# A change to a kernel

A Trainium2 kernel in raw Bass. Each change is traced through the code before it is run; then its result is given, and at the end why.

## The inputs

From the reference program:

~~~python
kernel_name = 'mk_audio_tower_d1_tok_audfeat512_r4_e2ca60'
~~~

The reference program's inputs, by name, type and shape:

~~~text
x: float32 [32, 750, 32]
L0_tok_W: float32 [128, 512]
L0_tok_b: float32 [128]
L0_attn_init_states: float32 [4, 64]
L0_attn_A: float32 [64, 64]
L0_attn_B: float32 [128, 256]
L0_attn_C: float32 [256, 128]
L0_attn_D: float32 [128, 128]
L0_ffn_gate_w: float32 [8, 128]
L0_ffn_biases: float32 [8]
L0_ffn_w1: float32 [8, 128, 256]
L0_ffn_w3: float32 [8, 128, 256]
L0_ffn_w2: float32 [8, 256, 128]
L0_ffn_sw1: float32 [128, 256]
L0_ffn_sw3: float32 [128, 256]
L0_ffn_sw2: float32 [256, 128]
~~~

## The kernel

This version passes the check below. Parts that the changes do not touch are left out, as marked.

~~~python
import math
from contextlib import ExitStack
import concourse.bass as bass
from concourse import mybir
F32 = mybir.dt.float32
BF16 = mybir.dt.bfloat16
I32 = mybir.dt.int32
U32 = mybir.dt.uint32
ALU = mybir.AluOpType
ACT = mybir.ActivationFunctionType
AX_X = mybir.AxisListType.X
P = 128
RING = 4
class Tile:
    def __init__(self, rnd, j, ring=RING):
        self.index = j if isinstance(rnd, int) else rnd * ring + j
        self.slot = j % ring
        self.turn = rnd + j // ring
        self.static = isinstance(rnd, int)
def wait_for(eng, sem, count):
    if isinstance(count, int) and count <= 0:
        return
    eng.wait_ge(sem, count)
def audio_tower_kernel(nc, x, tok_w, tok_b, init_states, a_mat, b_mat, c_mat, d_mat, gate_w, gate_b,
                       w1, w3, w2, sw1, sw3, sw2, out):
    B, T, F = x.shape
    D, PF = tok_w.shape
    HEADS, DH = init_states.shape
    E, _, HID = w1.shape
    STRIDE = PF // F // 2
    CH = STRIDE * F
    L = (T - 2 * STRIDE) // STRIDE + 1
    STEPS = P // B
    TILES = L // STEPS
    NH = CH // P
    NPAIR = HEADS * DH // P
    REGION = 1 << (TILES * P + 2 * P - 1).bit_length()
    RTILES = REGION // P
    RW = P + 4
    XR = 16
    WORD = 8
    NT = 2 * TILES + E - 1
    TOKENS = TILES * P
    PAD_RADIX = 1 << (TOKENS).bit_length()
    COLS = -(-(NT + 2) // WORD) * WORD
    EARLY = TILES * 12 // 23
    SPANS = [(n * EARLY // 4, (n + 1) * EARLY // 4) for n in range(4)] + [(EARLY, EARLY + 4), (EARLY + 4, EARLY + 8), (EARLY + 8, TILES)]
    assert D == P and B * STEPS == P and TILES * STEPS == L and CH == NH * P and NPAIR * P == HEADS * DH
    E2 = math.exp(2.0)
    EPS = 1e-5
    with ExitStack() as ctx:
        def sb(name, shape, dt=F32):
            return ctx.enter_context(nc.sbuf_tensor(name, shape, dt))
        def ps(name, shape, dt=F32):
            return ctx.enter_context(nc.psum_tensor(name, shape, dt))
        def sem(name):
            return ctx.enter_context(nc.semaphore(name))
        ident = sb("ident", [P, P])
# ... lines 59 to 61 left out
        w_raw = sb("w_raw", [P, PF])
        w_turned = sb("w_turned", [P, PF])
        wT = sb("wT", [P, 2 * NH, P])
        tok_b_bc = sb("tok_b_bc", [P, D])
        gate_b_bc = sb("gate_b_bc", [P, E])
        ad = sb("ad", [P, P])
        adT = sb("adT", [P, P])
        a2d = sb("a2d", [P, P])
        b_sb = sb("b_sb", [P, NPAIR, P])
        bT = sb("bT", [P, NPAIR, P])
        ba = sb("ba", [P, NPAIR, P])
        c_sb = sb("c_sb", [P, NPAIR, D])
        d_sb = sb("d_sb", [P, D])
        gate_raw = sb("gate_raw", [E, D])
        gateT = sb("gateT", [P, E])
        x0 = sb("x0", [P, NPAIR])
        xin = sb("xin", [P, L + 1, CH // STEPS])
        xT = sb("xT", [P, NH, (L + 1) * B])
        u = sb("u", [P, RING, D])
        uT = sb("uT", [P, RING, B + P])
        XT = sb("XT", [P, RING, NPAIR, P])
        xs = sb("xs", [P, NPAIR * P])
        xsT = sb("xsT", [P, NPAIR, P])
        send = sb("send", [P, TILES, 2, RW])
        tag_all = sb("tag_all", [P, TILES, 2], I32)
# ... lines 87 to 107 left out
        oh = sb("oh", [P, E], BF16)
        base = sb("base", [P, E])
        ranked = sb("ranked", [P, E])
        junk = sb("junk", [P, 2, E])
# ... lines 112 to 145 left out
        yin = xin[:, 0:L, :].rearrange("p (k j c) f -> p k j (c f)", k=TILES, j=2)
        rows_bank = ps("rows_bank", [P, 512])
        tok_ps = ps("tok_ps", [P, 512])
        uT_ps = ps("uT_ps", [P, 512])
        V_ps = ps("V_ps", [P, NPAIR, 256])
        xtok_ps = ps("xtok_ps", [P, 512])
        xsT_ps = ps("xsT_ps", [P, NPAIR, 256])
        y_ps = ps("y_ps", [P, 512])
        n_ps = ps("n_ps", [P, 512])
        up_ps = (tok_ps, y_ps)
        down_ps = (uT_ps, n_ps)
        rows_ps = (xtok_ps, rows_bank)
        hidT_ps = (V_ps[:, :, :].rearrange("p a b -> p (a b)"), xsT_ps[:, :, :].rearrange("p a b -> p (a b)"))
        shared_up_ps = hidT_ps
        shared_down_ps = rows_ps
        V = V_ps[:, :, 0:P]
        XSP = xsT_ps[:, :, 0:P]
        routed = nc.dram_tensor("routed", [E * REGION + P, RW], F32, kind="Internal").ap()
        results = nc.dram_tensor("results", [2 * TOKENS, D], F32, kind="Internal").ap()
        names = ("waits_passed w_loaded w_turned tok_b_loaded small_loaded late_loaded table_warm consts_made ad_zeroed "
                 "set_done set_copied set_vec "
                 "tok_done uT_done even_done odd_done xtok_done xsT_done y_done nT_done gate_done rank_done "
                 "xT_ready uT_copied even_copied odd_copied xsT_copied nT_copied std1_ready std2_ready "
                 "h_ready stats1_ready mom1_ready inv1_ready u_ready rowmax_ready rowinv_ready xs_ready "
                 "h2_ready stats2_ready mom2_ready inv2_ready xn_ready shift2_ready "
                 "biased_ready scores_read top_ready topi_ready pick_ready oh_ready "
                 "ranked_ready rank_read pickrank_ready slots_ready out_stored "
                 "ffn_loaded spare_padded pads_ready padded tables_made table_ready sig_ready prob_ready "
                 "sup_done sact_ready shid_ready sout_done sadded up_done act_ready hid_ready w_placed out_done yo_ready "
                 "xgT_done xgT_copied mid_ready fin_ready").split()
        S = type("S", (), {n: sem(n) for n in names})
        sent_back = [sem(f"sent_back{i}") for i in range(XR)]
        xg_loaded = [sem(f"xg_loaded{i}") for i in range(XR)]
        yin_loaded = {span: sem(f"yin_loaded{span[0]}") for span in SPANS}
        X_GROUPS = [(0, 5), (5, 9), (9, 13), (13, 17)] + [(n, min(n + 16, L + 1)) for n in range(17, L + 1, 16)]
        x_loaded = [sem(f"x_loaded{i}") for i in range(len(X_GROUPS))]
        scattered = [sem(f"scattered{i}") for i in range(RING)]
        by_quarter = x[:, 0:(L + 1) * STRIDE, :].rearrange("b (n g s) f -> g b n (s f)", g=STEPS, s=NH)
        CONSTS = 18
        ROW_RADIX = RTILES * E
        TOWER_LOOP = (RING, 2, 5, 2)
        block = ctx.enter_context(nc.Block())
        def run_steps(eng, step, last, loop=TOWER_LOOP, start=0):
            ring, first, end, shift = loop
            for s in range(start, first * ring + shift):
                step(0, s)
            with eng.Fori(first, end) as rnd:
                for s in range(shift, shift + ring):
                    step(rnd, s)
            for s in range(end * ring + shift, last + 1):
                step(0, s)
        def unrolled_steps(step, first, last):
            for s in range(first, last + 1):
                step(0, s)
        def wait_alone(eng, sem, count):
            wait_for(eng, sem, count)
            if not isinstance(count, int):
                eng.sem_inc(S.waits_passed, 1)
        def tile(rnd, s, lag, tiles=TILES, ring=RING):
            if isinstance(rnd, int) and not 0 <= s - lag < tiles:
                return None
            return Tile(rnd, s - lag, ring)
        def load_word(eng, w):
            return eng.value_load(expert_words[0:1, w:w + 1], min_val=0, max_val=E ** WORD - 1)
        def expert(k, in_words):
            return in_words[(k + 2) // WORD] // E ** ((k + 2) % WORD) % E
        def store_tile(eng, k):
            eng.dma_start(out.rearrange("b (k c) d -> k c b d", c=STEPS)[k], h2_all[:, k, :]).then_inc(S.out_stored, 16)
        @block.sync
        def _(sp):
            def load(group):
                n0, n1 = X_GROUPS[group]
                for g in range(STEPS):
                    sp.dma_start(xin[g * B:(g + 1) * B, n0:n1, :], by_quarter[g, :, n0:n1, :]).then_inc(x_loaded[group], 16)
            load(0)
            sp.dma_start(w_raw[:], tok_w).then_inc(S.w_loaded, 16)
            load(1)
            sp.dma_start(tok_b_bc[:], tok_b.unsqueeze(0).to_broadcast([P, D])).then_inc(S.tok_b_loaded, 16)
            load(2)
            sp.wait_ge(S.ad_zeroed, 1)
            for hp in range(2):
                sp.dma_start(ad[hp * DH:(hp + 1) * DH, hp * DH:(hp + 1) * DH], a_mat).then_inc(S.small_loaded, 16)
            sp.dma_start(b_sb[:, :, :], b_mat.rearrange("d (q m) -> d q m", q=NPAIR)).then_inc(S.small_loaded, 16)
            sp.dma_start(gate_raw[:], gate_w).then_inc(S.small_loaded, 16)
            sp.dma_start(x0[:], init_states.rearrange("h d -> (h d)").rearrange("(q p) -> p q", p=P), allow_slow_non_contiguous=True).then_inc(S.small_loaded, 16)
            load(3)
            sp.dma_start(gate_b_bc[:], gate_b.unsqueeze(0).to_broadcast([P, E])).then_inc(S.late_loaded, 16)
            sp.dma_start(c_sb[:, :, :], c_mat.rearrange("(q p) d -> p q d", p=P)).then_inc(S.late_loaded, 16)
            sp.dma_start(d_sb[:], d_mat).then_inc(S.late_loaded, 16)
            for group in range(4, len(X_GROUPS)):
                load(group)
            sp.dma_start(sw13[:, 0, :], sw1).then_inc(S.ffn_loaded, 16)
            sp.dma_start(sw13[:, 1, :], sw3).then_inc(S.ffn_loaded, 16)
            sp.dma_start(sw2_sb[:, :, :], sw2.rearrange("(q p) d -> p q d", p=P)).then_inc(S.ffn_loaded, 16)
            sp.dma_start(w_all[:, :, 0:HID], w1.rearrange("e p h -> p e h")).then_inc(S.ffn_loaded, 16)
            sp.dma_start(w_all[:, :, HID:2 * HID], w3.rearrange("e p h -> p e h")).then_inc(S.ffn_loaded, 16)
            for q in range(2):
                sp.dma_start(w_all[:, :, 2 * HID + q * D:2 * HID + (q + 1) * D], w2[:, q * P:(q + 1) * P, :].rearrange("e p d -> p e d")).then_inc(S.ffn_loaded, 16)
            sp.wait_ge(S.consts_made, CONSTS)
            sp.dma_start(routed[E * REGION - P:E * REGION, :], pad_row[:]).then_inc(S.spare_padded, 16)
            sp.wait_ge(S.pads_ready, 1)
# ... lines 247 to 270 left out
            for k0, k1 in SPANS:
                sp.dma_start(yin[:, k0:k1, :, :], by_tile[:, k0:k1, :, :]).then_inc(yin_loaded[k0, k1], 16)
            for k in range(TILES):
                sp.wait_ge(S.fin_ready, k + 1)
                store_tile(sp, k)
            sp.wait_ge(S.out_stored, 16 * TILES)
        @block.gpsimd
        def _(pool):
            pool.memset(ad[:], 0.0).then_inc(S.ad_zeroed, 1)
            pool.memset(ident[:], 0.0).then_inc(S.consts_made, 1)
            pool.memset(tri[:], 1.0).then_inc(S.consts_made, 1)
            pool.memset(ones[:], 1.0).then_inc(S.consts_made, 1)
            pool.iota(iota8[:], [[1, E]], base=0, channel_multiplier=0, allow_small_or_imprecise_dtypes=True).then_inc(S.consts_made, 1)
            pool.iota(base[:], [[REGION, E]], base=0, channel_multiplier=0, allow_small_or_imprecise_dtypes=True).then_inc(S.consts_made, 1)
            pool.memset(uT[:, 0, 0:B], 0.0).then_inc(S.consts_made, 1)
            pool.memset(XT[:, RING - 1, :, :], 0.0).then_inc(S.consts_made, 1)
            pool.iota(tag_all[:, :, :], [[2 * P, TILES], [1, 2]], base=0, channel_multiplier=2).then_inc(S.consts_made, 1)
            pool.iota(tile_no[:], [[1, COLS]], base=-2, channel_multiplier=0, allow_small_or_imprecise_dtypes=True).then_inc(S.consts_made, 1)
            pool.iota(region_at[:], [[REGION, E]], base=0, channel_multiplier=0, allow_small_or_imprecise_dtypes=True).then_inc(S.consts_made, 1)
            pool.memset(upto[:, :, :], 1.0).then_inc(S.consts_made, 1)
            pool.memset(pad_row[:], 0.0).then_inc(S.consts_made, 1)
            pool.memset(send[:, :, :, D:RW].rearrange("p t j a -> p (t j) a"), 0.0).then_inc(S.consts_made, 1)
            pool.wait_ge(S.consts_made, 13)
            pool.iota(pad_row[:, D:D + 1].bitcast(I32), [[0, 1]], base=2 * TOKENS, channel_multiplier=0).then_inc(S.consts_made, 1)
            pool.tensor_copy(send[:, :, :, D:D + 1].bitcast(I32).rearrange("p t j a -> p t (j a)"), tag_all[:, :, :]).then_inc(S.consts_made, 1)
            pool.affine_select(out=upto[:, :, :], in_=upto[:, :, :], compare_op=ALU.is_ge, fill=0.0, base=0,
                               pattern=[[1, E], [-1, E]], channel_multiplier=0).then_inc(S.consts_made, 1)
            pool.affine_select(out=ident[:], in_=ident[:], compare_op=ALU.not_equal, fill=1.0, base=0,
                               pattern=[[-1, P]], channel_multiplier=1).then_inc(S.consts_made, 1)
            pool.affine_select(out=tri[:], in_=tri[:], compare_op=ALU.is_gt, fill=0.0, base=0,
                               pattern=[[1, P]], channel_multiplier=-1).then_inc(S.consts_made, 1)
            for k in range(TILES):
                pool.wait_ge(S.xn_ready, k + 1)
                pool.wait_ge(S.slots_ready, k + 1)
                for j in range(2):
                    pool.indirect_dma_start(out=routed, out_offset=bass.IndirectOffsetOnAxis(ap=slot_all[:, k, j:j + 1], axis=0),
                                            in_=send[:, k, j, :], in_offset=None).then_inc(scattered[k % RING], 16)
            for k in range(NT):
                pool.wait_ge(S.yo_ready, k + 1)
                pool.indirect_dma_start(out=results, out_offset=bass.IndirectOffsetOnAxis(ap=xg[:, k % XR, D:D + 1].bitcast(I32), axis=0),
                                        in_=yo[:, k % XR, :], in_offset=None, bounds_check=2 * TOKENS - 1,
                                        oob_is_err=False).then_inc(sent_back[k % XR], 16)
        @block.tensor
        def _(pe):
            pe.wait_ge(S.consts_made, CONSTS)
            pe.wait_ge(S.w_turned, 2)
            for q in range(2 * NH):
                ins = pe.transpose(tok_ps[:, q * P:(q + 1) * P], w_turned[:, q * P:(q + 1) * P], ident[:])
            ins.then_inc(S.set_done, 1)
            def prepare():
                pe.wait_ge(S.small_loaded, 16 * 5)
                pe.transpose(y_ps[:, 0:P], ad[:], ident[:])
                for q in range(NPAIR):
                    pe.transpose(y_ps[:, (1 + q) * P:(2 + q) * P], b_sb[:, q, :], ident[:])
                pe.transpose(y_ps[:, 3 * P:3 * P + E], gate_raw[:], ident[0:E, 0:E]).then_inc(S.set_done, 1)
                pe.wait_ge(S.set_copied, 3)
                pe.matmul(y_ps[:, 0:P], adT[:], ad[:], start=True, stop=True)
                for q in range(NPAIR):
                    ins = pe.matmul(y_ps[:, (1 + q) * P:(2 + q) * P], bT[:, q, :], ad[:], start=True, stop=True)
                ins.then_inc(S.set_done, 1)
            def step(rnd, s):
                if t := tile(rnd, s, 5):
                    wait_for(pe, S.xs_ready, t.index + 1)
                    wait_for(pe, S.xsT_copied, t.index)
                    for q in range(NPAIR):
                        ins = pe.transpose(XSP[:, q, :], xs[:, q * P:(q + 1) * P], ident[:])
                    ins.then_inc(S.xsT_done, 1)
                if t := tile(rnd, s, 4):
                    wait_for(pe, S.odd_copied, t.index + 1)
                    wait_for(pe, S.xs_ready, t.index)
                    for q in range(NPAIR):
                        ins = pe.transpose(xtok_ps[:, q * P:(q + 1) * P], XT[:, t.slot, q, :], ident[:])
                    ins.then_inc(S.xtok_done, 1)
                if t := tile(rnd, s, 3):
                    wait_for(pe, S.uT_copied, t.index + 1)
                    wait_for(pe, S.odd_copied, t.index)
                    if t.static and t.index == 0:
                        pe.wait_ge(S.set_copied, 4)
                    for q in range(NPAIR):
                        pe.matmul(V[:, q, :], b_sb[:, q, :], uT[:, t.slot, B:B + P], start=q == 0, stop=False, skip_group_check=True)
                    for q in range(NPAIR):
                        pe.matmul(V[:, q, :], ba[:, q, :], uT[:, t.slot, 0:P], start=False, stop=False, skip_group_check=True)
                    prev = (t.slot - 1) % RING
                    if t.static and t.index == 0:
                        pe.wait_ge(S.set_vec, 1)
                        pe.matmul(V[:, :, 0:B], ad[:], XT[:, prev, :, P - B:P], start=False, stop=False, skip_group_check=True)
                    pe.matmul(V[:, :, 0:P // 2], a2d[:], XT[:, prev, :, P // 2:P], start=False, stop=False,
                              skip_group_check=True).then_inc(S.even_done, 1)
                if t := tile(rnd, s, 7):
                    wait_for(pe, S.xn_ready, t.index + 1)
                    wait_for(pe, S.scores_read, t.index)
                    pe.transpose(n_ps[:, 0:P], send[:, t.index, 0, 0:D], ident[:]).then_inc(S.nT_done, 1)
                if t := tile(rnd, s, 8):
                    wait_for(pe, S.oh_ready, t.index + 1)
                    wait_for(pe, S.uT_copied, min(t.index + 6, TILES) if t.static else t.index + 6)
                    pe.matmul(uT_ps[:, P:P + E], tri[:], oh[:], start=True, stop=True)
                    pe.matmul(uT_ps[:, P + E:P + 2 * E], ones[:], oh[:], start=True, stop=True).then_inc(S.rank_done, 1)
                if t := tile(rnd, s, 1):
                    wait_for(pe, S.xT_ready, t.index + 1)
                    wait_for(pe, S.h_ready, t.index)
                    if t.static and t.index == 0:
                        pe.wait_ge(S.set_copied, 1)
                    for q in range(2 * NH):
                        off = t.index * P + (q // NH) * B
                        ins = pe.matmul(tok_ps[:, 0:D], xT[:, q % NH, off:off + P], wT[:, q, :], start=q == 0, stop=q == 2 * NH - 1)
                    ins.then_inc(S.tok_done, 1)
                if t := tile(rnd, s, 7):
                    wait_for(pe, S.nT_copied, t.index + 1)
                    pe.matmul(n_ps[:, 2 * P:2 * P + E], nT[:], gateT[:], start=True, stop=True).then_inc(S.gate_done, 1)
                if t := tile(rnd, s, 3):
                    wait_for(pe, S.even_copied, t.index + 1)
                    pe.matmul(V[:, :, P // 2:P], a2d[:], XT[:, t.slot, :, 0:P // 2], start=False, stop=True,
                              skip_group_check=True).then_inc(S.odd_done, 1)
                if t := tile(rnd, s, 2):
                    wait_for(pe, S.u_ready, t.index + 1)
                    wait_for(pe, S.rank_read, t.index - 5)
                    pe.transpose(uT_ps[:, 0:P], u[:, t.slot, :], ident[:]).then_inc(S.uT_done, 1)
                if t := tile(rnd, s, 5):
                    wait_for(pe, S.xsT_copied, t.index + 1)
                    wait_for(pe, S.h2_ready, t.index)
                    if t.static and t.index == 0:
                        pe.wait_ge(S.late_loaded, 16 * 3)
                    for q in range(NPAIR):
                        pe.matmul(y_ps[:, 0:D], xsT[:, q, :], c_sb[:, q, :], start=q == 0, stop=False)
                    pe.matmul(y_ps[:, 0:D], uT[:, t.slot, B:B + P], d_sb[:], start=False, stop=True).then_inc(S.y_done, 1)
            step(0, 0)
            step(0, 1)
            prepare()
            unrolled_steps(step, 2, TILES + 5)
            pe.wait_ge(S.ffn_loaded, 16 * 7)
            def up(ps_bank, weights, xT_ap):
                for w in range(2):
                    for q in range(2):
                        at = (2 * w + q) * P
                        ins = pe.matmul(ps_bank[:, at:at + P], weights[:, w, q * P:(q + 1) * P], xT_ap, start=True, stop=True)
                return ins
            def shared_up(k):
                pe.wait_ge(S.shid_ready, max(k - 1, 0))
                up(shared_up_ps[k % 2], sw13, nT_all[:, k, :]).then_inc(S.sup_done, 1)
            def shared_down(k):
                pe.wait_ge(S.shid_ready, k + 1)
                pe.wait_ge(S.sadded, max(k - 1, 0))
                for q in range(2):
                    ins = pe.matmul(shared_down_ps[k % 2][:, 0:D], hid[:, k % 2, q, :], sw2_sb[:, q, :], start=q == 0, stop=q == 1)
                ins.then_inc(S.sout_done, 1)
            def shared(first, end, begun=0):
                for k in range(first, end):
                    if k >= first + begun:
                        shared_up(k)
                    if k > first:
                        shared_down(k - 1)
                shared_down(end - 1)
# ... lines 423 to 433 left out
            def transpose_rows(t):
                wait_for(pe, xg_loaded[t.slot], (t.turn + 1) * 16)
                wait_for(pe, S.xgT_copied, t.index - 1)
                pe.transpose(rows_ps[t.slot % 2][:, 0:P], xg[:, t.slot, 0:D], ident[:]).then_inc(S.xgT_done, 1)
            def step(s):
                if t := tile(0, s, 0, NT, XR):
                    wait_for(pe, S.xgT_copied, t.index + 1)
                    wait_for(pe, S.w_placed, t.index + 1)
                    wait_for(pe, S.hid_ready, t.index - 1)
                    for q in range(4):
                        ins = pe.matmul(up_ps[t.index % 2][:, q * P:(q + 1) * P], w_now[:, t.index % 3, q * P:(q + 1) * P],
                                        xgT[:, t.index % 4, :], start=True, stop=True)
                    ins.then_inc(S.up_done, 1)
                if t := tile(0, s, -2, NT, XR):
                    transpose_rows(t)
                if t := tile(0, s, 1, NT, XR):
                    wait_for(pe, S.hid_ready, t.index + 1)
                    wait_for(pe, S.yo_ready, t.index - 1)
                    for q in range(2):
                        ins = pe.matmul(down_ps[t.index % 2][:, 0:D], hid[:, t.index % 2, q, :], w_now[:, t.index % 3, 2 * HID + q * D:2 * HID + (q + 1) * D],
                                        start=q == 0, stop=q == 1)
                    ins.then_inc(S.out_done, 1)
            pe.wait_ge(S.table_ready, 2)
            transpose_rows(Tile(0, 0, XR))
            transpose_rows(Tile(0, 1, XR))
            for s in range(NT + 1):
                step(s)
            pe.wait_ge(S.xgT_copied, NT)
            shared(EARLY, TILES)
        @block.scalar
        def _(act):
            def copy(o, i, scale=1.0):
                return act.activation(o, i, ACT.Copy, scale=scale)
            act.wait_ge(S.consts_made, 4)
            act.activation(warm[:], iota8[:, 0:1], ACT.Sqrt, bias=EPS).then_inc(S.table_warm, 1)
            act.wait_ge(S.set_done, 1)
            copy(wT[:, :, :], tok_ps[:, :].rearrange("p (q d) -> p q d", q=2 * NH)).then_inc(S.set_copied, 1)
            def step(rnd, s):
                if t := tile(rnd, s, 5):
                    wait_for(act, S.xsT_done, t.index + 1)
                    copy(xsT[:, :, :], XSP, scale=E2).then_inc(S.xsT_copied, 1)
                if t := tile(rnd, s, 2):
                    wait_for(act, S.mom1_ready, t.index + 1)
                    act.activation(std1[:], mom1[:, 1:2], ACT.Sqrt, bias=EPS).then_inc(S.std1_ready, 1)
                if t := tile(rnd, s, 6):
                    wait_for(act, S.mom2_ready, t.index + 1)
                    act.activation(std2[:], mom2[:, 1:2], ACT.Sqrt, bias=EPS).then_inc(S.std2_ready, 1)
                if t := tile(rnd, s, 3):
                    wait_for(act, S.even_done, t.index + 1)
                    copy(XT[:, t.slot, :, 0:P // 2], V[:, :, 0:P // 2]).then_inc(S.even_copied, 1)
                if t := tile(rnd, s, 7):
                    wait_for(act, S.nT_done, t.index + 1)
                    copy(nT[:], n_ps[:, 0:P])
                    copy(nT_all[:, bass.ds(t.index, 1), :].rearrange("p a d -> p (a d)"), n_ps[:, 0:P]).then_inc(S.nT_copied, 1)
                if t := tile(rnd, s, 3):
                    wait_for(act, S.odd_done, t.index + 1)
                    copy(XT[:, t.slot, :, P // 2:P], V[:, :, P // 2:P]).then_inc(S.odd_copied, 1)
                if t := tile(rnd, s, 2):
                    wait_for(act, S.uT_done, t.index + 1)
                    copy(uT[:, t.slot, B:B + P], uT_ps[:, 0:P])
                    copy(uT[:, (t.slot + 1) % RING, 0:B], uT_ps[:, P - B:P]).then_inc(S.uT_copied, 1)
                if t := tile(rnd, s, 6):
                    wait_for(act, S.shift2_ready, t.index + 1)
                    h2 = h2_all[:, t.index, :].unsqueeze(1).to_broadcast([P, 2, D])
                    act.activation(send[:, t.index, :, 0:D], h2, ACT.Identity, bias=shift2[:], scale=inv2[:]).then_inc(S.xn_ready, 1)
            step(0, 0)
            step(0, 1)
            act.wait_ge(S.set_done, 2)
            copy(adT[:], y_ps[:, 0:P])
            copy(gateT[:], y_ps[:, 3 * P:3 * P + E]).then_inc(S.set_copied, 1)
            copy(bT[:, :, :], y_ps[:, P:3 * P].rearrange("p (q d) -> p q d", q=NPAIR)).then_inc(S.set_copied, 1)
            act.wait_ge(S.set_done, 3)
            copy(a2d[:], y_ps[:, 0:P])
            copy(ba[:, :, :], y_ps[:, P:3 * P].rearrange("p (q d) -> p q d", q=NPAIR)).then_inc(S.set_copied, 1)
            unrolled_steps(step, 2, TILES + 5)
            act.activation(warm[:], iota8[:, 0:1], ACT.Sigmoid)
            unrolled_steps(step, TILES + 6, TILES + 7)
            act.wait_ge(S.scores_read, TILES)
            act.activation(sig[:, :, :], top_s[:, :, 0:2], ACT.Sigmoid).then_inc(S.sig_ready, 1)
            def shared_silu(k):
                act.wait_ge(S.sup_done, k + 1)
                act.wait_ge(S.shid_ready, max(k - 1, 0))
                act.activation(act_h[:, k % 2, :], shared_up_ps[k % 2][:, 0:2 * P], ACT.Silu).then_inc(S.sact_ready, 1)
            for k in range(EARLY):
                shared_silu(k)
            def copy_rows(t):
                wait_for(act, S.xgT_done, t.index + 1)
                copy(xgT[:, t.index % 4, :], rows_ps[t.slot % 2][:, 0:P]).then_inc(S.xgT_copied, 1)
            def step(s):
                if t := tile(0, s, 0, NT, XR):
                    wait_for(act, S.up_done, t.index + 1)
                    wait_for(act, S.hid_ready, t.index - 1)
                    act.activation(act_h[:, t.index % 2, :], up_ps[t.index % 2][:, 0:2 * P], ACT.Silu).then_inc(S.act_ready, 1)
                if t := tile(0, s, -2, NT, XR):
                    copy_rows(t)
                if t := tile(0, s, 1, NT, XR):
                    wait_for(act, S.out_done, t.index + 1)
                    if t.index >= XR:
                        act.wait_ge(sent_back[t.slot], t.turn * 16)
                    copy(yo[:, t.slot, :], down_ps[t.index % 2][:, 0:D]).then_inc(S.yo_ready, 1)
            copy_rows(Tile(0, 0, XR))
            copy_rows(Tile(0, 1, XR))
# ... lines 536 to 541 left out
        def _(dve):
            dve.wait_ge(S.w_loaded, 16)
            for h in range(2):
                dve.tensor_copy(w_turned[:, h * CH:(h + 1) * CH].rearrange("d (s g f) -> d s g f", s=NH, g=STEPS),
                                w_raw[:, h * CH:(h + 1) * CH].rearrange("d (g s f) -> d s g f", s=NH, g=STEPS)).then_inc(S.w_turned, 1)
            dve.wait_ge(S.consts_made, CONSTS)
            def step(rnd, s):
                ln1, ln2, srt, cho, mx = (tile(rnd, s, lag) for lag in (2, 6, 8, 7, 4))
                if t := ln1:
                    h1 = h2_all[:, bass.ds(t.index, 1), :].rearrange("p a d -> p (a d)")
                    wait_for(dve, S.tok_done, t.index + 1)
                    dve.tensor_tensor(h1, tok_ps[:, 0:D], tok_b_bc[:], ALU.add).then_inc(S.h_ready, 1)
                if t := srt:
                    wait_alone(dve, S.topi_ready, t.index + 1)
                    pick = pick_all[:, bass.ds(t.index, 1), :, :].rearrange("p a j e -> p (a j) e")
                    dve.tensor_tensor(pick, iota8[:].unsqueeze(1).to_broadcast([P, 2, E]),
                                      top_i[:, 0:2].unsqueeze(2).to_broadcast([P, 2, E]), ALU.is_equal).then_inc(S.pick_ready, 1)
                if t := ln2:
                    h2 = h2_all[:, bass.ds(t.index, 1), :].rearrange("p a d -> p (a d)")
                    wait_for(dve, S.y_done, t.index + 1)
                    dve.tensor_tensor(h2, y_ps[:, 0:D], h2, ALU.add).then_inc(S.h2_ready, 1)
                if t := srt:
                    wait_for(dve, S.pick_ready, t.index + 1)
# ... lines 565 to 577 left out
                if t := mx:
                    wait_for(dve, S.xtok_done, t.index + 1)
                    xh = xtok_ps[:, 0:NPAIR * P].rearrange("p (h d) -> p h d", h=HEADS)
                    dve.tensor_reduce(rowmax[:], xh, AX_X, ALU.max, apply_absolute_value=True).then_inc(S.rowmax_ready, 1)
                if t := ln1:
                    wait_for(dve, S.std1_ready, t.index + 1)
# ... lines 584 to 596 left out
                if t := mx:
                    wait_for(dve, S.rowinv_ready, t.index + 1)
                    dve.tensor_tensor(xs[:].rearrange("p (h d) -> p h d", h=HEADS), xh,
                                      rowinv[:].unsqueeze(2).to_broadcast([P, HEADS, DH]), ALU.mult).then_inc(S.xs_ready, 1)
                if t := srt:
                    wait_for(dve, S.rank_done, t.index + 1)
                    wait_for(dve, S.rank_read, t.index)
                    dve.tensor_tensor(ranked[:], uT_ps[:, P:P + E], base[:], ALU.add).then_inc(S.ranked_ready, 1)
                    dve.tensor_tensor(base[:], base[:], uT_ps[:, P + E:P + 2 * E], ALU.add).then_inc(S.rank_read, 1)
                if t := cho:
                    wait_for(dve, S.gate_done, t.index + 1)
                    dve.tensor_tensor(biased[:], n_ps[:, 2 * P:2 * P + E], gate_b_bc[:], ALU.add).then_inc(S.biased_ready, 1)
                    dve.max(top_s[:, t.index, :], n_ps[:, 2 * P:2 * P + E]).then_inc(S.scores_read, 1)
                if t := srt:
                    wait_for(dve, S.ranked_ready, t.index + 1)
                    pick = pick_all[:, bass.ds(t.index, 1), :, :].rearrange("p a j e -> p (a j) e")
                    dve.tensor_tensor(junk[:, :, :], pick, ranked[:].unsqueeze(1).to_broadcast([P, 2, E]), ALU.mult).then_inc(S.pickrank_ready, 1)
                if t := cho:
                    wait_alone(dve, S.biased_ready, t.index + 1)
# ... lines 616 to 623 left out
                if t := tile(rnd, s, -1):
                    n0, n1 = (0 if t.index == 0 else 4 * t.index + 1), 4 * t.index + 5
                    group = [n1 <= end for _, end in X_GROUPS].index(True)
                    dve.wait_ge(x_loaded[group], 16 * STEPS)
                    dve.transpose(xT[:, :, n0 * B:n1 * B].rearrange("p q (n b) -> p n q b", b=B),
                                  xin[:, n0:n1, :].rearrange("p n (q f) -> p n q f", q=NH)).then_inc(S.xT_ready, 1)
            step(0, -1)
            dve.wait_ge(S.tok_b_loaded, 16)
            step(0, 0)
            step(0, 1)
            step(0, 2)
            dve.wait_ge(S.small_loaded, 16 * 5)
            for q in range(NPAIR):
                ins = dve.tensor_copy(XT[:, RING - 1, q, P - B:P], x0[:, q:q + 1].to_broadcast([P, B]))
            ins.then_inc(S.set_vec, 1)
            dve.wait_ge(S.late_loaded, 16 * 3)
            unrolled_steps(step, 3, TILES + 8)
            def gate_hidden(turn, banks, done):
                dve.tensor_tensor(hid[:, turn, :, :].rearrange("p q n -> p (q n)"), act_h[:, turn, :],
                                  banks[turn][:, 2 * P:4 * P], ALU.mult).then_inc(done, 1)
            def shared_gate(k):
                dve.wait_ge(S.sact_ready, k + 1)
                dve.wait_ge(S.sout_done, max(k - 1, 0))
                gate_hidden(k % 2, shared_up_ps, S.shid_ready)
            def shared_add(k):
                dve.wait_ge(S.sout_done, k + 1)
                dve.tensor_tensor(h2_all[:, k, :], shared_down_ps[k % 2][:, 0:D], h2_all[:, k, :], ALU.add).then_inc(S.sadded, 1)
            def early(k):
                shared_gate(k)
                if k > 0:
                    shared_add(k - 1)
            made = 0
            def link(ins):
                nonlocal made
                made += 1
                ins.then_inc(S.tables_made, 1)
                dve.wait_ge(S.tables_made, made)
            def over(ap, n):
                return ap.unsqueeze(1).to_broadcast([1, n, E])
            def pack(o, i, radix, first=0):
                pairs = i[:, first:first + 2 * o.shape[1]].rearrange("a (n two) -> a n two", two=2)
                return dve.scalar_tensor_tensor(out=o[:], in0=pairs[:, :, 1], scalar=float(radix), in1=pairs[:, :, 0], op0=ALU.mult, op1=ALU.add)
            dve.wait_ge(S.rank_read, TILES)
            link(dve.tensor_tensor(cnt_f[:], base[0:1, :], region_at[0:1, :], ALU.subtract))
            pack(pad_words, cnt_f, PAD_RADIX).then_inc(S.pads_ready, 1)
            early(0)
# ... lines 670 to 674 left out
            early(1)
            link(dve.tensor_tensor(past[:, :, :], tile_no[:].unsqueeze(2).to_broadcast([1, COLS, E]), over(ends[:], COLS), ALU.is_ge))
            link(dve.tensor_reduce(t_exp[:], past[:, :, :], AX_X, ALU.add))
            early(2)
# ... lines 679 to 695 left out
            link(dve.reciprocal(sig_inv[:], sig_sum[:]))
            dve.tensor_tensor(prob[:, :, :], sig[:, :, :], sig_inv[:].unsqueeze(2).to_broadcast([P, TILES, 2]), ALU.mult).then_inc(S.prob_ready, 1)
            dve.wait_ge(S.table_ready, 2)
            words = []
# ... lines 700 to 704 left out
            def place_weights(k):
                wait_for(dve, S.out_done, k - 2)
                dve.tensor_copy(w_now[:, k % 3, :], w_all[:, bass.ds(expert(k, words), 1), :].rearrange("p a h -> p (a h)")).then_inc(S.w_placed, 1)
# ... lines 708 to 718 left out
            def combine(k0, k1):
                dve.wait_ge(S.sadded, k1)
                for k in range(k0, k1):
                    dve.scalar_tensor_tensor(out=h2_all[:, k, :], in0=yin[:, k, 0, :], scalar=prob[:, k, 0:1], in1=h2_all[:, k, :],
                                             op0=ALU.mult, op1=ALU.add).then_inc(S.mid_ready, 1)
                for k in range(k0, k1):
                    dve.wait_ge(S.mid_ready, k + 1)
                    dve.scalar_tensor_tensor(out=h2_all[:, k, :], in0=yin[:, k, 1, :], scalar=prob[:, k, 1:2], in1=h2_all[:, k, :],
                                             op0=ALU.mult, op1=ALU.add).then_inc(S.fin_ready, 1)
# ... lines 728 to 741 left out
_INS = ["x", "L0_tok_W", "L0_tok_b", "L0_attn_init_states", "L0_attn_A", "L0_attn_B", "L0_attn_C", "L0_attn_D",
        "L0_ffn_gate_w", "L0_ffn_biases", "L0_ffn_w1", "L0_ffn_w3", "L0_ffn_w2", "L0_ffn_sw1", "L0_ffn_sw3", "L0_ffn_sw2"]
_OUT = ((32, 92, 128), "float32")
def kernel(**inputs):
# ... lines 746 to 751 left out
    for name in _INS:
        a = _np.ascontiguousarray(inputs[name])
        arrays[f"in_{name}_dram"] = a
        args.append(nc.dram_tensor(f"in_{name}_dram", a.shape, _mybir.dt.from_np(a.dtype), kind="ExternalInput").ap())
    shape, dtype = _OUT
    args.append(nc.dram_tensor("out_dram", shape, _mybir.dt.from_np(_np.dtype(dtype)), kind="ExternalOutput").ap())
# ... lines 758 to 761 left out
~~~

## The check

Each version is built for the chip and then run in the instruction-level simulator with its race detector on. The run must end, and the outputs must be finite and agree with the reference within bounds. A version can fail by a data race, a semaphore race, a deadlock, NaN or inf, wrong values, a read of memory that it has not written, or a refusal by the build. The simulator fills memory that was never written with NaN and refuses most reads of bytes that still belong to an earlier tile.

## Change 1, to the kernel above

~~~diff
--- before.py
+++ after.py
@@ -162,7 +162,7 @@
         XSP = xsT_ps[:, :, 0:P]
         routed = nc.dram_tensor("routed", [E * REGION + P, RW], F32, kind="Internal").ap()
         results = nc.dram_tensor("results", [2 * TOKENS, D], F32, kind="Internal").ap()
-        names = ("waits_passed w_loaded w_turned tok_b_loaded small_loaded late_loaded table_warm consts_made ad_zeroed "
+        names = ("waits_passed w_loaded w_turned tok_b_loaded small_loaded late_loaded table_warm consts_made ad_zeroed ident_zeroed ident_made x0_loaded gate_loaded "
                  "set_done set_copied set_vec "
                  "tok_done uT_done even_done odd_done xtok_done xsT_done y_done nT_done gate_done rank_done "
                  "xT_ready uT_copied even_copied odd_copied xsT_copied nT_copied std1_ready std2_ready "
@@ -181,7 +181,7 @@
         x_loaded = [sem(f"x_loaded{i}") for i in range(len(X_GROUPS))]
         scattered = [sem(f"scattered{i}") for i in range(RING)]
         by_quarter = x[:, 0:(L + 1) * STRIDE, :].rearrange("b (n g s) f -> g b n (s f)", g=STEPS, s=NH)
-        CONSTS = 18
+        CONSTS = 16
         ROW_RADIX = RTILES * E
         TOWER_LOOP = (RING, 2, 5, 2)
         block = ctx.enter_context(nc.Block())
@@ -218,18 +218,11 @@
                 for g in range(STEPS):
                     sp.dma_start(xin[g * B:(g + 1) * B, n0:n1, :], by_quarter[g, :, n0:n1, :]).then_inc(x_loaded[group], 16)
             load(0)
-            sp.dma_start(w_raw[:], tok_w).then_inc(S.w_loaded, 16)
+            sp.dma_start(tok_b_bc[:], tok_b.unsqueeze(0).to_broadcast([P, D])).then_inc(S.tok_b_loaded, 16)
             load(1)
-            sp.dma_start(tok_b_bc[:], tok_b.unsqueeze(0).to_broadcast([P, D])).then_inc(S.tok_b_loaded, 16)
+            sp.dma_start(x0[:], init_states.rearrange("h d -> (h d)").rearrange("(q p) -> p q", p=P), allow_slow_non_contiguous=True).then_inc(S.x0_loaded, 16)
             load(2)
-            sp.wait_ge(S.ad_zeroed, 1)
-            for hp in range(2):
-                sp.dma_start(ad[hp * DH:(hp + 1) * DH, hp * DH:(hp + 1) * DH], a_mat).then_inc(S.small_loaded, 16)
-            sp.dma_start(b_sb[:, :, :], b_mat.rearrange("d (q m) -> d q m", q=NPAIR)).then_inc(S.small_loaded, 16)
-            sp.dma_start(gate_raw[:], gate_w).then_inc(S.small_loaded, 16)
-            sp.dma_start(x0[:], init_states.rearrange("h d -> (h d)").rearrange("(q p) -> p q", p=P), allow_slow_non_contiguous=True).then_inc(S.small_loaded, 16)
             load(3)
-            sp.dma_start(gate_b_bc[:], gate_b.unsqueeze(0).to_broadcast([P, E])).then_inc(S.late_loaded, 16)
             sp.dma_start(c_sb[:, :, :], c_mat.rearrange("(q p) d -> p q d", p=P)).then_inc(S.late_loaded, 16)
             sp.dma_start(d_sb[:], d_mat).then_inc(S.late_loaded, 16)
             for group in range(4, len(X_GROUPS)):
@@ -277,7 +270,10 @@
         @block.gpsimd
         def _(pool):
             pool.memset(ad[:], 0.0).then_inc(S.ad_zeroed, 1)
-            pool.memset(ident[:], 0.0).then_inc(S.consts_made, 1)
+            pool.memset(ident[:], 0.0).then_inc(S.ident_zeroed, 1)
+            pool.wait_ge(S.ident_zeroed, 1)
+            pool.affine_select(out=ident[:], in_=ident[:], compare_op=ALU.not_equal, fill=1.0, base=0,
+                               pattern=[[-1, P]], channel_multiplier=1).then_inc(S.ident_made, 1)
             pool.memset(tri[:], 1.0).then_inc(S.consts_made, 1)
             pool.memset(ones[:], 1.0).then_inc(S.consts_made, 1)
             pool.iota(iota8[:], [[1, E]], base=0, channel_multiplier=0, allow_small_or_imprecise_dtypes=True).then_inc(S.consts_made, 1)
@@ -290,13 +286,11 @@
             pool.memset(upto[:, :, :], 1.0).then_inc(S.consts_made, 1)
             pool.memset(pad_row[:], 0.0).then_inc(S.consts_made, 1)
             pool.memset(send[:, :, :, D:RW].rearrange("p t j a -> p (t j) a"), 0.0).then_inc(S.consts_made, 1)
-            pool.wait_ge(S.consts_made, 13)
+            pool.wait_ge(S.consts_made, 12)
             pool.iota(pad_row[:, D:D + 1].bitcast(I32), [[0, 1]], base=2 * TOKENS, channel_multiplier=0).then_inc(S.consts_made, 1)
             pool.tensor_copy(send[:, :, :, D:D + 1].bitcast(I32).rearrange("p t j a -> p t (j a)"), tag_all[:, :, :]).then_inc(S.consts_made, 1)
             pool.affine_select(out=upto[:, :, :], in_=upto[:, :, :], compare_op=ALU.is_ge, fill=0.0, base=0,
                                pattern=[[1, E], [-1, E]], channel_multiplier=0).then_inc(S.consts_made, 1)
-            pool.affine_select(out=ident[:], in_=ident[:], compare_op=ALU.not_equal, fill=1.0, base=0,
-                               pattern=[[-1, P]], channel_multiplier=1).then_inc(S.consts_made, 1)
             pool.affine_select(out=tri[:], in_=tri[:], compare_op=ALU.is_gt, fill=0.0, base=0,
                                pattern=[[1, P]], channel_multiplier=-1).then_inc(S.consts_made, 1)
             for k in range(TILES):
@@ -312,22 +306,26 @@
                                         oob_is_err=False).then_inc(sent_back[k % XR], 16)
         @block.tensor
         def _(pe):
-            pe.wait_ge(S.consts_made, CONSTS)
+            pe.wait_ge(S.ident_made, 1)
             pe.wait_ge(S.w_turned, 2)
             for q in range(2 * NH):
                 ins = pe.transpose(tok_ps[:, q * P:(q + 1) * P], w_turned[:, q * P:(q + 1) * P], ident[:])
             ins.then_inc(S.set_done, 1)
-            def prepare():
-                pe.wait_ge(S.small_loaded, 16 * 5)
+            def turn_small():
+                pe.wait_ge(S.small_loaded, 16 * 3)
                 pe.transpose(y_ps[:, 0:P], ad[:], ident[:])
                 for q in range(NPAIR):
-                    pe.transpose(y_ps[:, (1 + q) * P:(2 + q) * P], b_sb[:, q, :], ident[:])
-                pe.transpose(y_ps[:, 3 * P:3 * P + E], gate_raw[:], ident[0:E, 0:E]).then_inc(S.set_done, 1)
+                    ins = pe.transpose(y_ps[:, (1 + q) * P:(2 + q) * P], b_sb[:, q, :], ident[:])
+                ins.then_inc(S.set_done, 1)
+            def square():
                 pe.wait_ge(S.set_copied, 3)
                 pe.matmul(y_ps[:, 0:P], adT[:], ad[:], start=True, stop=True)
                 for q in range(NPAIR):
                     ins = pe.matmul(y_ps[:, (1 + q) * P:(2 + q) * P], bT[:, q, :], ad[:], start=True, stop=True)
                 ins.then_inc(S.set_done, 1)
+            def turn_gate():
+                pe.wait_ge(S.gate_loaded, 16 * 2)
+                pe.transpose(rows_bank[:, 0:E], gate_raw[:], ident[0:E, 0:E]).then_inc(S.set_done, 1)
             def step(rnd, s):
                 if t := tile(rnd, s, 5):
                     wait_for(pe, S.xs_ready, t.index + 1)
@@ -376,6 +374,8 @@
                     ins.then_inc(S.tok_done, 1)
                 if t := tile(rnd, s, 7):
                     wait_for(pe, S.nT_copied, t.index + 1)
+                    if t.index == 0:
+                        pe.wait_ge(S.set_copied, 5)
                     pe.matmul(n_ps[:, 2 * P:2 * P + E], nT[:], gateT[:], start=True, stop=True).then_inc(S.gate_done, 1)
                 if t := tile(rnd, s, 3):
                     wait_for(pe, S.even_copied, t.index + 1)
@@ -389,13 +389,16 @@
                     wait_for(pe, S.xsT_copied, t.index + 1)
                     wait_for(pe, S.h2_ready, t.index)
                     if t.static and t.index == 0:
-                        pe.wait_ge(S.late_loaded, 16 * 3)
+                        pe.wait_ge(S.late_loaded, 16 * 2)
                     for q in range(NPAIR):
                         pe.matmul(y_ps[:, 0:D], xsT[:, q, :], c_sb[:, q, :], start=q == 0, stop=False)
                     pe.matmul(y_ps[:, 0:D], uT[:, t.slot, B:B + P], d_sb[:], start=False, stop=True).then_inc(S.y_done, 1)
+            turn_small()
             step(0, 0)
             step(0, 1)
-            prepare()
+            square()
+            turn_gate()
+            pe.wait_ge(S.consts_made, CONSTS)
             unrolled_steps(step, 2, TILES + 5)
             pe.wait_ge(S.ffn_loaded, 16 * 7)
             def up(ps_bank, weights, xT_ap):
@@ -464,10 +467,17 @@
         def _(act):
             def copy(o, i, scale=1.0):
                 return act.activation(o, i, ACT.Copy, scale=scale)
-            act.wait_ge(S.consts_made, 4)
+            act.dma_start(w_raw[:], tok_w).then_inc(S.w_loaded, 16)
+            act.wait_ge(S.ad_zeroed, 1)
+            for hp in range(2):
+                act.dma_start(ad[hp * DH:(hp + 1) * DH, hp * DH:(hp + 1) * DH], a_mat).then_inc(S.small_loaded, 16)
+            act.dma_start(b_sb[:, :, :], b_mat.rearrange("d (q m) -> d q m", q=NPAIR)).then_inc(S.small_loaded, 16)
+            act.wait_ge(S.consts_made, 3)
             act.activation(warm[:], iota8[:, 0:1], ACT.Sqrt, bias=EPS).then_inc(S.table_warm, 1)
             act.wait_ge(S.set_done, 1)
             copy(wT[:, :, :], tok_ps[:, :].rearrange("p (q d) -> p q d", q=2 * NH)).then_inc(S.set_copied, 1)
+            act.dma_start(gate_raw[:], gate_w).then_inc(S.gate_loaded, 16)
+            act.dma_start(gate_b_bc[:], gate_b.unsqueeze(0).to_broadcast([P, E])).then_inc(S.gate_loaded, 16)
             def step(rnd, s):
                 if t := tile(rnd, s, 5):
                     wait_for(act, S.xsT_done, t.index + 1)
@@ -499,12 +509,13 @@
             step(0, 0)
             step(0, 1)
             act.wait_ge(S.set_done, 2)
-            copy(adT[:], y_ps[:, 0:P])
-            copy(gateT[:], y_ps[:, 3 * P:3 * P + E]).then_inc(S.set_copied, 1)
+            copy(adT[:], y_ps[:, 0:P]).then_inc(S.set_copied, 1)
             copy(bT[:, :, :], y_ps[:, P:3 * P].rearrange("p (q d) -> p q d", q=NPAIR)).then_inc(S.set_copied, 1)
             act.wait_ge(S.set_done, 3)
             copy(a2d[:], y_ps[:, 0:P])
             copy(ba[:, :, :], y_ps[:, P:3 * P].rearrange("p (q d) -> p q d", q=NPAIR)).then_inc(S.set_copied, 1)
+            act.wait_ge(S.set_done, 4)
+            copy(gateT[:], rows_bank[:, 0:E]).then_inc(S.set_copied, 1)
             unrolled_steps(step, 2, TILES + 5)
             act.activation(warm[:], iota8[:, 0:1], ACT.Sigmoid)
             unrolled_steps(step, TILES + 6, TILES + 7)
@@ -632,11 +643,11 @@
             step(0, 0)
             step(0, 1)
             step(0, 2)
-            dve.wait_ge(S.small_loaded, 16 * 5)
+            dve.wait_ge(S.x0_loaded, 16)
             for q in range(NPAIR):
                 ins = dve.tensor_copy(XT[:, RING - 1, q, P - B:P], x0[:, q:q + 1].to_broadcast([P, B]))
             ins.then_inc(S.set_vec, 1)
-            dve.wait_ge(S.late_loaded, 16 * 3)
+            dve.wait_ge(S.gate_loaded, 16 * 2)
             unrolled_steps(step, 3, TILES + 8)
             def gate_hidden(turn, banks, done):
                 dve.tensor_tensor(hid[:, turn, :, :].rearrange("p q n -> p (q n)"), act_h[:, turn, :],
~~~

### Trace

1. Hunks in order.
 - `names`: adds semaphores `ident_zeroed`, `ident_made`, `x0_loaded`, `gate_loaded`.
 - `CONSTS` goes from 18 to 16.
 - SP: `w_raw`, `ad`, `b_sb`, `gate_raw` and `gate_b_bc` loads leave; `x0` moves up onto `x0_loaded`; the `ad_zeroed` wait leaves.
 - Pool: `ident` is built early on its own semaphores; the inner wait goes from 13 to 12.
 - PE: the first wait becomes `ident_made`; `prepare` splits into `turn_small` (before `step(0, 0)`), `square` and `turn_gate` (into `rows_bank`); the `CONSTS` wait moves before step 2; lag 7 gains `set_copied` 5; `late_loaded` becomes 32.
 - ACT: issues `w_raw`, `ad`, `b_sb`, `gate_raw` and `gate_b_bc`; waits `consts_made` 3; `adT` increments alone; `gateT` is copied from `rows_bank` after `set_done` 4.
 - DVE: waits `x0_loaded` 16 and `gate_loaded` 32 in place of `small_loaded` 80 and `late_loaded` 48.

2. Semaphore budget. The printed list holds 78 names. Add 16 `sent_back`, 16 `xg_loaded`, 7 `yin_loaded`, 4 `scattered`, and `x_loaded`: L = 92 gives 4 groups plus starts 17, 33, 49, 65, 81, so 9. That is 130, now 134. The Trainium skill's overview gives 256 per core, of which some are reserved; there is room.

3. Does `consts_made` still add up? Before the inner wait: `tri`, `ones`, `iota8`, `base`, `uT`, `XT`, `tag_all`, `tile_no`, `region_at`, `upto`, `pad_row`, `send` = 12, matching `wait_ge(S.consts_made, 12)`. After it: `pad_row` iota, `send` copy, `upto`, `tri` = 4. Total 16 = `CONSTS`. ACT's value 3 covers `tri`, `ones`, `iota8`, and it reads only `iota8` for the warm-up. All the counts agree.

4. `ident` is memset with `ident_zeroed`, Pool waits 1, then `affine_select` runs in place and increments `ident_made`. The in-place read is ordered by a wait. PE's initial transposes read `w_turned` and `ident`, guarded by `w_turned` 2 and `ident_made` 1. Nothing else is read there.

5. What did PE's early `CONSTS` wait cover that now runs before it? `turn_small`: `ad`, `b_sb`, `ident`. `step(0, 0)`: lag 1 gives index -1, so empty. `step(0, 1)`: tile 0 at lag 1 reads `xT` and `wT`, under `xT_ready` 1 and `set_copied` 1. `square`: `adT`, `bT`, `ad`. `turn_gate`: `gate_raw`, `ident`. The memset pieces `uT[:, 0, 0:B]`, `XT[:, RING - 1]`, `tri` and `ones` are first read at steps 3 and 8, after `pe.wait_ge(S.consts_made, CONSTS)`. Does ACT write `uT` or `XT` unordered with Pool's memsets? Its first such write follows `uT_done` 1, issued by PE in step 2, after PE's `CONSTS` wait. Ordered through PE.

6. The `ad` load: ACT waits `ad_zeroed` 1, then issues two `ad` DMAs and one for `b_sb`, each 16 on `small_loaded`. PE waits 48, the whole total, so no partial count can satisfy it. The off-diagonal zeros come from Pool before `ad_zeroed`, hence before the DMA issue and before 48 is reached. `w_loaded` has one increment of 16, and DVE waits 16 before reading `w_raw`. These DMAs are plain copies without cast, legal on the ACT hardware-descriptor path.

7. Other load counts. `gate_loaded`: `gate_raw` + `gate_b_bc` = 32; PE and DVE both wait 32. `late_loaded`: `c_sb` + `d_sb` = 32; PE waits 32 before tile 0's `y_ps` matmuls. `x0_loaded`: 16, waited on before DVE copies `x0`. DVE lost `late_loaded` and `small_loaded`: of their buffers its printed code reads `x0` and `gate_b_bc`, the latter first at step 7, past the 32 wait. Lines 565 to 577, 584 to 596 and 616 to 623 are left out (partly left out: DVE, step).

8. Trace of `set_done` and `set_copied`. PE: `wT` transposes give `set_done` 1, `turn_small` 2, `square` 3, `turn_gate` 4. ACT: `wT` gives `set_copied` 1, `adT` 2, `bT` 3, `a2d` then `ba` 4, `gateT` 5. `square` waits 3, so both `adT` and `bT` are complete. V at tile 0 waits 4, so `ba` is done; `a2d` precedes it on ACT's strict FIFO, the increment riding the later activation. The `nT`/`gateT` matmul at step 7, index 0, waits 5. Every reader has its value.

9. PSUM. Could `turn_small`, now earlier, collide? It writes `y_ps` columns 0 to 383 while ACT may read `tok_ps`; these are different 512-fp32 tensors, one bank each. `square` rewrites `y_ps` only after `set_copied` 3, when ACT has finished both reads. `turn_gate` writes `rows_bank[:, 0:E]` while ACT reads `y_ps` for `a2d` and `ba`: different banks. ACT reads `rows_bank` after `set_done` 4. Tile 0's `y_ps` matmul at step 5 follows `set_copied` 4. The next printed use of `rows_bank` is `rows_ps[1]`/`shared_down_ps[1]` in the FFN, after PE passed `set_copied` 5 at step 7, so the read for `gateT` is finished.
 The transpose has `gate_raw` [E, D] into 128 partitions by E columns, fp32, same form as before. `step(0, 1)` overwrites `tok_ps` behind `set_copied` 1. No overlap remains.

10. Accumulation bits. The `square` matmuls each are start and stop in disjoint column groups, completed one by one; clearing the bank's bits between them loses nothing. The later `rows_bank` uses start with a transpose or `start=q == 0`, so the new write leaves no stale sum behind.

11. Is there a cycle? `turn_small` waits for ACT DMAs that need only Pool's first memset. ACT waits `consts_made` 3 (Pool, unblocked), then `set_done` 1, which PE posts before `turn_small`. ACT issues the gate loads before `step(0, 0)` and `step(0, 1)`, both empty for it (smallest lag 2). It then waits `set_done` 2, 3, 4; PE needs `set_copied` 3 between, posted after 2, and `xT_ready` 1 from DVE `step(0, -1)`, which needs `x_loaded`, `w_loaded` and `CONSTS`. DVE `step(0, 2)` needs `std1_ready` from ACT's step 2, reached after `set_done` 4; PE reaches `turn_gate` without any DVE event beyond `xT_ready` 1. `set_vec` follows DVE `step(0, 2)`, which needs PE tile 0 only, issued in `step(0, 1)`. PE's tile 1 at step 2 needs `h_ready` 1, posted by DVE `step(0, 2)` straight after `tok_done`. No cycle forms.

12. SP without `ad_zeroed`: it no longer touches `ad`. Its later `CONSTS` wait guards `pad_row`, whose iota and memset are among the 16. The last tiles (index 22, step 29 on ACT, step 30 on PE if reached) are unaffected, since the added lag 7 wait fires only at index 0.

13. Weighing: no fault is found. The riskiest new access is `gateT` through `rows_bank`, a bank later shared with the FFN; it is closed by `pe.wait_ge(S.set_copied, 5)`. The next riskiest is the late `CONSTS` wait, closed by its place before step 2. The forecast is that the version passes.

Verdict before the run: it passes the check (chance of passing: 94 in 100).

### Result

The version passed the check. It also gave the right result on a Trainium2 chip.

## Why change 1 passed

A near version failed with a data race:

~~~text
PsumBankConflict: PSUM bank conflict (core 0): Activation READ(y_ps) and the earlier PE WRITE(y_ps) both use PSUM bank 6, partitions 0-31, and nothing orders them: the earlier instruction is PE instruction #15 and engine Activation is only synchronized with PE instructions through #14.
Prior Instruction I-1524 :  PE Matmult wait:S[gate_loaded]>=32 out=[dt.float32@y_ps_set+384:[[512, 128], [1, 8]]] in=[dt.float32@ident_set:[[128, 8], [1, 8]], dt.float32@gate_raw_set:[[128, 8], [1, 128]]] start_tensor_calc=True stop_tensor_calc=True is_transpose=True tile_size=(32, 128) tile_position=(0, 0)  update:S[set_done]++1
[cut]
~~~

From that version to this one:

~~~diff
--- before.py
+++ after.py
@@ -326,5 +326,5 @@
             def turn_gate():
                 pe.wait_ge(S.gate_loaded, 16 * 2)
-                pe.transpose(y_ps[:, 3 * P:3 * P + E], gate_raw[:], ident[0:E, 0:E]).then_inc(S.set_done, 1)
+                pe.transpose(rows_bank[:, 0:E], gate_raw[:], ident[0:E, 0:E]).then_inc(S.set_done, 1)
             def step(rnd, s):
                 if t := tile(rnd, s, 5):
@@ -516,5 +516,5 @@
             copy(ba[:, :, :], y_ps[:, P:3 * P].rearrange("p (q d) -> p q d", q=NPAIR)).then_inc(S.set_copied, 1)
             act.wait_ge(S.set_done, 4)
-            copy(gateT[:], y_ps[:, 3 * P:3 * P + E]).then_inc(S.set_copied, 1)
+            copy(gateT[:], rows_bank[:, 0:E]).then_inc(S.set_copied, 1)
             unrolled_steps(step, 2, TILES + 5)
             act.activation(warm[:], iota8[:, 0:1], ACT.Sigmoid)
~~~

The easiest place to break is the gate transpose, which now runs apart from the other small transposes. PE issues `turn_gate()` straight after `square()`, whose increment brings `set_done` to 3. ACT wakes on `act.wait_ge(S.set_done, 3)` and reads `y_ps` for `a2d` and `ba`. Nothing makes PE wait for those reads before the gate transpose.

`pe.transpose(rows_bank[:, 0:E], gate_raw[:], ident[0:E, 0:E])` is safe because it writes another bank, and ACT reads that bank for `gateT` only after `set_done` 4.

The near version wrote `y_ps[:, 3 * P:3 * P + E]` instead. Its message names PE instruction #15 writing `y_ps_set+384` against an ACT read of `y_ps`, both in bank 6, partitions 0-31, with ACT synchronized only through #14. The ACT read is likely the `a2d` or `ba` copy, since the reading instruction is cut. Disjoint columns do not help: the Trainium skill's PSUM page and the message both judge by bank and partitions.

In the earlier kernel the gate transpose carried the increment that made `set_done` 2. ACT's first reads waited for it, and the squaring matmuls waited for `set_copied` 3, so the shared bank was ordered.

The trace in hindsight. Step 9 decided it: while ACT reads `y_ps` for `a2d` and `ba`, `turn_gate` writes `rows_bank`, another bank, which is exactly the pair the near version put into one bank. Step 8 gives the matching order, `set_done` 1 to 4 and `set_copied` 1 to 5. The recounts hold: 78 names, 9 `x_loaded` groups, 130 then 134 semaphores, and 12 + 4 = 16 increments of `consts_made`. Step 7 says that part of DVE's step is left out, and step 11's use of `std1_ready` passes through such lines; the pass shows no race or deadlock there in the simulator. The chip's right result is reported separately.

To carry over. When a PE write is split off from a group that shared one PSUM bank and one semaphore value, check which reads of that bank the preceding increment already releases. Disjoint columns do not separate the two engines; another bank or a wait does.
